# A change to a kernel

A Trainium2 kernel in Tile. Each change is traced through the code before it is run; then its result is given, and at the end why.

## The kernel

This version passes the check below.

~~~python
from contextlib import ExitStack
import numpy as np
import concourse.bass as bass
import concourse.tile as tile
from concourse import mybir
from concourse.masks import make_identity
from concourse._compat import with_exitstack
F32 = mybir.dt.float32
BF16 = mybir.dt.bfloat16
I32 = mybir.dt.int32
AF = mybir.ActivationFunctionType
ALU = mybir.AluOpType
AX = mybir.AxisListType
PSUM = bass.MemoryType.PSUM
P = 128
IB = 512
TB = IB // P
WB = 2 * IB
OWN = 704
LN_EPS = 1e-5
ALPHA = 0.2
E_MAX = 60.0
GAP = 64.0
@with_exitstack
def adj_resnorm_d4(ctx: ExitStack, tc: tile.TileContext, x_in, xT_in, adj, adjT, w0g, w0gT, a0, w1a, b1a,
                   w1b, b1b, w2, w2T, att_src, att_dst, b2, w3s, w3n, out):
    nc = tc.nc
    N, F = x_in.shape
    NT = N // P
    NB = N // IB
    NW = N // WB
    HID = w1a.shape[2]
    HH = HID // P
    H = att_src.shape[1]
    FO = F // H
    const = ctx.enter_context(tc.tile_pool(name="const", bufs=1))
    state = ctx.enter_context(tc.tile_pool(name="state", bufs=1))
    small = ctx.enter_context(tc.tile_pool(name="small", bufs=3))
    def load_const(src, shape, name):
        t = const.tile(shape, F32, name=name)
        nc.scalar.dma_start(t, src)
        return t
    x = state.tile([P, NT, F], F32, name="x")
    xT = state.tile([P, N], F32, name="xT")
    W0T = load_const(w0gT, [P, F], "W0T")
    A0 = load_const(a0, [P, 2], "A0")
    W0 = load_const(w0g, [P, F], "W0")
    for g in range(NB):
        nc.scalar.dma_start(xT[:, g * IB:(g + 1) * IB], xT_in[:, g * IB:(g + 1) * IB])
    B1A = load_const(b1a, [P, HH], "B1A")
    B1B = load_const(b1b, [P, 1], "B1B")
    W2 = load_const(w2, [P, F], "W2")
    ATS = load_const(att_src.rearrange("o h f -> (h f) o"), [P, 1], "ATS")
    ATD = load_const(att_dst.rearrange("o h f -> (h f) o"), [P, 1], "ATD")
    B2R = load_const(b2.to_broadcast([P, F]), [P, F], "B2R")
    W2S = const.tile([P, F + H], F32, name="W2S")
    nc.scalar.dma_start(W2S[:, 0:F], w2T)
    W3 = const.tile([P, 2, F], F32, name="W3")
    nc.scalar.dma_start(W3[:, 0, :], w3n)
    nc.scalar.dma_start(W3[:, 1, :], w3s)
    nc.scalar.dma_start(x, x_in.rearrange("(t p) f -> p t f", p=P))
    ident = const.tile([P, P], F32, name="ident")
    make_identity(nc, ident)
    nc.gpsimd.tensor_tensor(W3[:, 1, :], W3[:, 1, :], ident, ALU.add)
    ones = const.tile([P, 1], F32, name="ones")
    nc.vector.memset(ones, 1.0)
    rdeg = const.tile([P, NT], F32, name="rdeg")
    mv = const.tile([P, NT, 2], F32, name="mv")
    es = const.tile([P, NT, H], F32, name="es")
    cs = const.tile([P, NT, H], F32, name="cs")
    flag = const.tile([1, 1], I32, name="flag")
    def chunk(pool, src, ib, c):
        t = pool.tile([P, TB, IB], F32, name="chunk")
        nc.sync.dma_start(
            t, src[c * IB:(c + 1) * IB, ib * IB:(ib + 1) * IB].rearrange("(k p) i -> p k i", p=P))
        return t
    def transpose4(pool, name, src):
        p = pool.tile([P, TB, P], F32, name=name)
        for k in range(TB):
            nc.tensor.transpose(p[:, k, :], src(k), ident)
        return p
    def stats(r, t):
        st = small.tile([P, 6], F32, name="st")
        nc.vector.bn_stats(st, r)
        nc.vector.bn_aggr(mv[:, t, :], st)
    def normalize(r, g, on_act=False):
        tb = slice(g * TB, (g + 1) * TB)
        s = small.tile([P, TB], F32, name="rstd")
        nc.vector.tensor_scalar_add(s, mv[:, tb, 1], LN_EPS)
        nc.scalar.activation(s, s, AF.Sqrt)
        nc.vector.reciprocal(s, s)
        if on_act:
            m = small.tile([P, TB], F32, name="mean")
            nc.vector.scalar_tensor_tensor(m, mv[:, tb, 0], -1.0, s, op0=ALU.mult, op1=ALU.mult)
        for k in range(TB):
            if on_act:
                nc.scalar.activation(r[:, k, :], r[:, k, :], AF.Identity, bias=m[:, k:k + 1], scale=s[:, k:k + 1])
            else:
                nc.vector.tensor_scalar(r[:, k, :], r[:, k, :], mv[:, g * TB + k, 0:1], s[:, k:k + 1],
                                        op0=ALU.subtract, op1=ALU.mult)
    def normalize_x(g, pool, name):
        normalize(x[:, g * TB:(g + 1) * TB, :], g)
        p = transpose4(pool, name, lambda k: x[:, g * TB + k, :])
        nc.scalar.copy(xT[:, g * IB:(g + 1) * IB], p.rearrange("p k i -> p (k i)"))
    def layer0_general(ps_acc, ps_tr, ps_mm):
        nc.scalar.dma_start(xT, xT_in)
        nc.scalar.dma_start(x, x_in.rearrange("(t p) f -> p t f", p=P))
        with tc.tile_pool(name="g0", bufs=1) as l0:
            hw = state.tile([P, NT, F], F32, name="hw", tag="v")
            ep = l0.tile([P, N], F32, name="ep")
            em = l0.tile([P, N], F32, name="em")
            with tc.tile_pool(name="g0a", bufs=2) as l0a, tc.tile_pool(name="g0ld", bufs=4) as ld:
                u = l0a.tile([P, NT, 2], F32, name="u", bufs=1)
                for g in range(NB):
                    blk = slice(g * IB, (g + 1) * IB)
                    pT = ps_acc.tile([P, IB], F32, name="pacc")
                    nc.tensor.matmul(pT, W0, xT[:, blk], start=True, stop=True)
                    hwT = l0a.tile([P, IB], F32, name="hwT")
                    nc.scalar.copy(hwT, pT)
                    pn = ps_mm.tile([P, TB, F], F32, name="pmm")
                    for k in range(TB):
                        nc.tensor.matmul(pn[:, k, :], xT[:, g * IB + k * P:g * IB + (k + 1) * P], W0,
                                         start=True, stop=True)
                    nc.vector.tensor_copy(hw[:, g * TB:(g + 1) * TB, :], pn)
                    pu = ps_tr.tile([P, TB, 2], F32, name="ptr")
                    for k in range(TB):
                        nc.tensor.matmul(pu[:, k, :], hwT[:, k * P:(k + 1) * P], A0, start=True, stop=True)
                    nc.vector.tensor_copy(u[:, g * TB:(g + 1) * TB, :], pu)
                up = l0a.tile([P, NT, 2, 3], BF16, name="up", bufs=1)
                un = l0a.tile([P, NT, 2, 3], BF16, name="un", bufs=1)
                for part in range(3):
                    nc.vector.tensor_copy(up[:, :, :, part], u)
                    if part < 2:
                        nc.vector.tensor_sub(u, u, up[:, :, :, part])
                for s in range(2):
                    nc.vector.tensor_copy(un[:, :, s, :], up[:, :, 1 - s, :])
                sel = l0a.tile([6, 2, P], F32, name="sel", bufs=1)
                nc.vector.memset(sel, 0.0)
                nc.vector.memset(sel[0:3, 0, :], 1.0)
                nc.vector.tensor_scalar(sel[:, 1, :], sel[:, 0, :], -1.0, 1.0, op0=ALU.mult, op1=ALU.add)
                for ib in range(NB):
                    pe = ps_acc.tile([6, IB], F32, name="pacc")
                    for c in range(NB):
                        a = chunk(ld, adjT, ib, c)
                        pos = l0a.tile([P, TB, IB], BF16, name="pos")
                        neg = l0a.tile([P, TB, IB], BF16, name="neg")
                        nc.vector.tensor_scalar(pos, a, 0.0, None, op0=ALU.is_gt)
                        nc.vector.tensor_scalar(neg, a, 0.0, None, op0=ALU.is_lt)
                        for k in range(TB):
                            jt = c * TB + k
                            nc.tensor.matmul(pe, up[:, jt].rearrange("p s t -> p (s t)"), pos[:, k, :],
                                             start=jt == 0, stop=False)
                            nc.tensor.matmul(pe, un[:, jt].rearrange("p s t -> p (s t)"), neg[:, k, :],
                                             start=False, stop=jt == NT - 1)
                    parts = l0a.tile([6, IB], F32, name="parts")
                    nc.scalar.copy(parts, pe)
                    for s, e in ((0, ep), (1, em)):
                        pb = ps_mm.tile([P, IB], F32, name="pmm")
                        nc.tensor.matmul(pb, sel[:, s, :], parts, start=True, stop=True)
                        blk = e[:, ib * IB:(ib + 1) * IB]
                        nc.scalar.copy(blk, pb)
                        nc.vector.scalar_tensor_tensor(blk, blk, ALPHA, blk, op0=ALU.mult, op1=ALU.max)
                lo = l0a.tile([P, 2], F32, name="lo", bufs=1)
                nc.vector.tensor_reduce(lo[:, 0:1], ep, AX.X, ALU.min)
                nc.vector.tensor_reduce(lo[:, 1:2], em, AX.X, ALU.min)
                nc.vector.tensor_tensor(lo[:, 0:1], lo[:, 0:1], lo[:, 1:2], ALU.min)
                for e in (ep, em):
                    nc.vector.tensor_scalar(e, e, lo[:, 0:1], GAP, op0=ALU.subtract, op1=ALU.add)
            with tc.tile_pool(name="g0r", bufs=2) as l0r:
                for t in range(NT):
                    a = l0r.tile([P, N], F32, name="arow")
                    nc.sync.dma_start(a, adj[t * P:(t + 1) * P, :])
                    s = l0r.tile([P, N], F32, name="s")
                    m = small.tile([P, 1], F32, name="m")
                    mq = small.tile([P, 4], F32, name="mq")
                    nc.vector.scalar_tensor_tensor(s, a, 0.0, ep, op0=ALU.is_gt, op1=ALU.mult)
                    for h in range(4):
                        q = slice(h * N // 4, (h + 1) * N // 4)
                        sn = l0r.tile([P, N // 4], F32, name="sn")
                        nc.vector.scalar_tensor_tensor(sn, a[:, q], 0.0, em[:, q], op0=ALU.is_lt, op1=ALU.mult)
                        nc.vector.tensor_tensor_reduce(s[:, q], s[:, q], sn, 1.0, 0.0, ALU.add, ALU.max,
                                                       accum_out=mq[:, h:h + 1])
                    nc.vector.tensor_reduce(m, mq, AX.X, ALU.max)
                    nc.vector.tensor_scalar_mul(m, m, -1.0)
                    z = small.tile([P, 1], F32, name="zr")
                    nc.scalar.activation(s, s, AF.Exp, bias=m, accum_out=z)
                    nc.vector.reciprocal(z, z)
                    nc.vector.tensor_mul(s, s, a)
                    gT = l0r.tile([P, NT, P], F32, name="gT", bufs=1)
                    po = ps_acc.tile([P, F], F32, name="pacc")
                    for g in range(NB):
                        p = transpose4(ps_tr, "ptr", lambda k: s[:, (g * TB + k) * P:(g * TB + k + 1) * P])
                        nc.scalar.copy(gT[:, g * TB:(g + 1) * TB, :], p)
                    for jt in range(NT):
                        nc.tensor.matmul(po, gT[:, jt, :], hw[:, jt, :], start=jt == 0, stop=jt == NT - 1)
                    nc.vector.scalar_tensor_tensor(x[:, t, :], po, z, x[:, t, :], op0=ALU.mult, op1=ALU.add)
                    stats(x[:, t, :], t)
            for g in range(NB):
                normalize_x(g, ps_tr, "ptr")
    def layer0(ld, ps_acc, ps_tr, ps_mm):
        with tc.tile_pool(name="l0", bufs=1) as l0, tc.tile_pool(name="l0w", bufs=2) as l0w, \
                tc.tile_pool(name="ps_den", bufs=2, space=PSUM) as ps_den:
            hw = state.tile([P, NT, F], F32, name="hw", tag="v")
            numT = state.tile([P, N], F32, name="numT", tag="yn")
            u = l0.tile([P, NT, 2], F32, name="u")
            both = l0.tile([P, NT, 32], BF16, name="both")
            xp = l0.tile([P, NT, 32], BF16, name="xp")
            e = l0.tile([P, NT], F32, name="e")
            xe = l0.tile([P, NT], F32, name="xe")
            den = l0.tile([P, NT], F32, name="den")
            bad = l0.tile([P, NB * NB + 2], F32, name="bad")
            sel = l0.tile([P, 2], F32, name="sel")
            nc.vector.memset(both, 0.0)
            nc.vector.memset(xp, 0.0)
            for col in range(2):
                nc.vector.tensor_reduce(sel[:, col:col + 1],
                                        ident.rearrange("p (q c) -> p q c", q=4)[:, :, 3 * col:3 * col + 3],
                                        AX.XY, ALU.add)
            def split3(dst, col, v):
                for part in range(3):
                    nc.vector.tensor_copy(dst[:, :, col + part], v)
                    if part < 2:
                        nc.vector.tensor_sub(v, v, dst[:, :, col + part])
            WA = l0.tile([P, F + 2], F32, name="WA")
            pw = ps_mm.tile([P, 2], F32, name="pmm")
            nc.tensor.matmul(pw, W0T, A0, start=True, stop=True)
            nc.vector.tensor_copy(WA[:, 0:F], W0)
            nc.vector.tensor_copy(WA[:, F:F + 2], pw)
            for g in range(NB):
                tb = slice(g * TB, (g + 1) * TB)
                for half in range(2):
                    two = slice(g * TB + 2 * half, g * TB + 2 * half + 2)
                    pn = ps_mm.tile([P, 2, F + 2], F32, name="pmm")
                    for k in range(2):
                        t = g * TB + 2 * half + k
                        nc.tensor.matmul(pn[:, k, :], xT[:, t * P:(t + 1) * P], WA, start=True, stop=True)
                    nc.vector.tensor_copy(u[:, two, :], pn[:, :, F:F + 2])
                    nc.scalar.copy(hw[:, two, :], pn[:, :, 0:F])
                split3(both[:, tb, :], 0, u[:, tb, 0])
            def masks(a):
                pos = l0w.tile([P, TB, IB], BF16, name="pos", bufs=4)
                nc.vector.tensor_scalar(pos, a, 0.0, None, op0=ALU.is_gt)
                return pos
            def edge_sums(pe, pos, j, wgt, first, last):
                for k in range(TB):
                    nc.tensor.matmul(pe[32 * k:32 * k + 32, :], wgt[:, j * TB + k, :], pos[:, k, :],
                                     start=first, stop=last)
            def columns(pe):
                parts = l0w.tile([P, IB], F32, name="parts")
                nc.scalar.copy(parts, pe)
                pc = ps_tr.tile([P, TB, 2], F32, name="ptr")
                for k in range(TB):
                    nc.tensor.matmul(pc[:, k, :], parts[:, k * P:(k + 1) * P], sel, start=True, stop=True)
                return pc
            def product(p, j, a, first, last):
                for k in range(TB):
                    nc.tensor.matmul(p, hw[:, j * TB + k, :], a[:, k, :], start=first and k == 0,
                                     stop=last and k == TB - 1)
            def diagonal(i, p, pe, a, pos):
                product(p, i, a, i == 0, True)
                edge_sums(pe, pos, i, xp, True, True)
                nc.scalar.copy(numT[:, i * IB:(i + 1) * IB], p)
                tb = slice(i * TB, (i + 1) * TB)
                nc.vector.tensor_add(den[:, tb], columns(pe)[:, :, 1], den[:, tb])
            rest = None
            for i in range(NB):
                tb = slice(i * TB, (i + 1) * TB)
                p = ps_acc.tile([P, IB], F32, name="pacc")
                pe = ps_den.tile([P, IB], F32, name="pden")
                order = list(range(i + 1, NB)) + list(range(i)) + [i]
                for n, j in enumerate(order):
                    a = chunk(ld, adjT, i, j)
                    pos = masks(a)
                    edge_sums(pe, pos, j, both, n == 0, n == NB - 1)
                    junk = l0w.tile([P, TB, IB], BF16, name="junk", bufs=1)
                    nc.scalar.activation(junk, a, AF.Relu, scale=-1.0, accum_out=bad[:, i * NB + n:i * NB + n + 1])
                    if n == 1 and rest:
                        diagonal(*rest)
                    if j < i:
                        product(p, j, a, j == 0, False)
                sums = columns(pe)
                nc.vector.tensor_copy(e[:, tb], sums[:, :, 0])
                nc.vector.tensor_copy(den[:, tb], sums[:, :, 1])
                nc.vector.scalar_tensor_tensor(e[:, tb], e[:, tb], ALPHA, e[:, tb], op0=ALU.mult, op1=ALU.max)
                nc.vector.tensor_scalar(xe[:, tb], e[:, tb], -E_MAX, E_MAX, op0=ALU.max, op1=ALU.min)
                nc.scalar.activation(xe[:, tb], xe[:, tb], AF.Exp)
                nc.vector.tensor_mul(hw[:, tb, :], hw[:, tb, :], xe[:, tb][:, :, None].to_broadcast([P, TB, F]))
                split3(xp[:, tb, :], 3, xe[:, tb])
                nc.vector.tensor_copy(both[:, tb, 3:6], xp[:, tb, 3:6])
                rest = (i, p, pe, a, pos)
            last = NB * NB
            nc.vector.tensor_reduce(bad[:, last:last + 1], e, AX.X, ALU.max)
            nc.vector.tensor_scalar(bad[:, last:last + 1], bad[:, last:last + 1], E_MAX, None, op0=ALU.is_gt)
            nc.vector.tensor_reduce(bad[:, last + 1:last + 2], e, AX.X, ALU.min)
            nc.vector.tensor_scalar(bad[:, last + 1:last + 2], bad[:, last + 1:last + 2], -E_MAX, None, op0=ALU.is_lt)
            def finish(i):
                tb = slice(i * TB, (i + 1) * TB)
                z = small.tile([P, TB], F32, name="z")
                nc.vector.tensor_scalar_max(z, den[:, tb], 1e-27)
                nc.vector.reciprocal(z, z)
                nc.vector.scalar_tensor_tensor(z, den[:, tb], 0.0, z, op0=ALU.is_gt, op1=ALU.mult)
                q = transpose4(ps_tr, "ptr", lambda k: numT[:, (i * TB + k) * P:(i * TB + k + 1) * P])
                for k in range(TB):
                    t = i * TB + k
                    nc.vector.scalar_tensor_tensor(x[:, t, :], q[:, k, :], z[:, k:k + 1], x[:, t, :],
                                                   op0=ALU.mult, op1=ALU.add)
                    stats(x[:, t, :], t)
                normalize_x(i, ps_tr, "ptr")
            finished = []
            todo = [NB - 1]
            for i in range(NB - 1):
                tb = slice(i * TB, (i + 1) * TB)
                p = ps_acc.tile([P, IB], F32, name="pacc")
                pe = ps_den.tile([P, IB], F32, name="pden")
                for j in range(i + 1, NB):
                    a = chunk(ld, adjT, i, j)
                    edge_sums(pe, masks(a), j, xp, j == i + 1, j == NB - 1)
                    product(p, j, a, j == i + 1, j == NB - 1)
                    if rest:
                        diagonal(*rest)
                        rest = None
                    elif todo:
                        finished.append(todo.pop())
                        finish(finished[-1])
                blk = numT[:, i * IB:(i + 1) * IB]
                nc.vector.tensor_add(blk, p, blk)
                nc.vector.tensor_add(den[:, tb], columns(pe)[:, :, 1], den[:, tb])
                todo.append(i)
            for i in todo:
                finish(i)
                finished.append(i)
            total = small.tile([P, 2], F32, name="total")
            nc.vector.tensor_reduce(total[:, 0:1], bad, AX.X, ALU.add)
            nc.vector.tensor_scalar(total[:, 1:2], total[:, 0:1], 0.0, None, op0=ALU.not_equal)
            pb = ps_mm.tile([1, 2], F32, name="pmm")
            nc.tensor.matmul(pb, ones, total, start=True, stop=True)
            nc.vector.tensor_copy(flag, pb[:, 1:2])
        return finished
    def network(usual):
        with ExitStack() as whole:
            enter = lambda **kw: whole.enter_context(tc.tile_pool(reuse_waits="tile", **kw))
            l1_pools = ExitStack()
            with ExitStack() as first, ExitStack() as l1h_pool:
                ps_acc, ps_tr, ps_mm = [first.enter_context(tc.tile_pool(name=n, bufs=2, space=PSUM, reuse_waits="tile"))
                                        for n in ("ps_acc", "ps_tr", "ps_mm")]
                if not usual:
                    layer0_general(ps_acc, ps_tr, ps_mm)
                    finished = list(range(NB))
                ld = enter(name="ld", bufs=6)
                if usual:
                    finished = layer0(ld, ps_acc, ps_tr, ps_mm)
                dv = state.tile([96, N], BF16, name="dv")
                selD = state.tile([96, H, P], BF16, name="selD")
                l1 = l1_pools.enter_context(tc.tile_pool(name="l1", bufs=1, reuse_waits="tile"))
                l1w = l1_pools.enter_context(tc.tile_pool(name="l1w", bufs=2, reuse_waits="tile"))
                l1h = l1h_pool.enter_context(tc.tile_pool(name="l1h", bufs=1, reuse_waits="tile"))
                W1A = l1h.tile([P, 3, HID], F32, name="W1A")
                nc.scalar.dma_start(W1A, w1a.rearrange("k p f -> p k f"))
                W1B = l1h.tile([P, 3 * HH, F], F32, name="W1B")
                nc.scalar.dma_start(W1B, w1b.rearrange("k (h p) f -> p (k h) f", p=P))
                def elu(dst, p, bias):
                    r = l1w.tile([P, IB], F32, name="elu_r")
                    n = l1w.tile([P, IB], F32, name="elu_n")
                    nc.scalar.activation(r, p, AF.Relu, bias=bias)
                    nc.vector.tensor_scalar(n, p, bias, 0.0, op0=ALU.add, op1=ALU.min)
                    nc.scalar.activation(n, n, AF.Exp)
                    nc.vector.scalar_tensor_tensor(dst, n, -1.0, r, op0=ALU.add, op1=ALU.add)
                def propagate(stationary, order=range(NB), look=None):
                    for ib in range(NB):
                        p = ps_acc.tile([P, IB], F32, name="pacc")
                        for n, c in enumerate(order):
                            a = chunk(ld, adjT, ib, c)
                            if look:
                                look(a, n == 0)
                            for k in range(TB):
                                nc.tensor.matmul(p, stationary(c * TB + k), a[:, k, :], start=n == 0 and k == 0,
                                                 stop=n == NB - 1 and k == TB - 1)
                        yield ib, slice(ib * IB, (ib + 1) * IB), p
                t1 = state.tile([P, NT, F], F32, name="t1", tag="yn")
                t1T = l1.tile([P, N], F32, name="t1T", tag="t1T")
                hT = l1h.tile([P, HH, N], F32, name="hT")
                wd = l1h.tile([P, HH, F], F32, name="wd")
                nc.vector.tensor_sub(wd, W1B[:, 0:HH, :], W1B[:, 2 * HH:3 * HH, :])
                w2x = l1h.tile([P, HH, F], F32, name="w2x")
                nc.vector.tensor_scalar_mul(w2x, W1B[:, 2 * HH:3 * HH, :], 2.0)
                dsum = l1h.tile([P, IB], F32, name="dsum")
                def degree(a, first_one):
                    s = l1h.tile([P, 2, IB], F32, name="dhalf")
                    nc.vector.tensor_add(s, a[:, 0:2, :], a[:, 2:4, :])
                    if first_one:
                        nc.vector.tensor_add(dsum, s[:, 0, :], s[:, 1, :])
                    else:
                        nc.vector.tensor_add(dsum, dsum, s[:, 0, :])
                        nc.vector.tensor_add(dsum, dsum, s[:, 1, :])
                for ib, blk, p in propagate(lambda jt: x[:, jt, :], finished, degree):
                    nc.scalar.copy(t1T[:, blk], p)
                    pd = ps_mm.tile([P, TB], F32, name="pmm")
                    for k in range(TB):
                        nc.tensor.matmul(pd[:, k:k + 1], dsum[:, k * P:(k + 1) * P], ones, start=True, stop=True)
                    nc.vector.tensor_scalar_max(rdeg[:, ib * TB:(ib + 1) * TB], pd, 1.0)
                    q = transpose4(ps_tr, "ptr", lambda k: t1T[:, (ib * TB + k) * P:(ib * TB + k + 1) * P])
                    nc.vector.tensor_copy(t1[:, ib * TB:(ib + 1) * TB, :], q)
                nc.vector.reciprocal(rdeg, rdeg)
                v = state.tile([P, NT, F], F32, name="v")
                for ib, blk, p in propagate(lambda jt: t1[:, jt, :]):
                    t2T = l1w.tile([P, IB], F32, name="t2T")
                    nc.vector.scalar_tensor_tensor(t2T, p, 2.0, xT[:, blk], op0=ALU.mult, op1=ALU.subtract)
                    for hh in range(HH):
                        ph = ps_mm.tile([P, IB], F32, name="pmm")
                        for k, r in enumerate((xT[:, blk], t1T[:, blk], t2T)):
                            nc.tensor.matmul(ph, W1A[:, k, hh * P:(hh + 1) * P], r, start=k == 0, stop=k == 2)
                        elu(hT[:, hh, blk], ph, B1A[:, hh:hh + 1])
                    q = ps_tr.tile([P, TB, F], F32, name="ptr")
                    for k in range(TB):
                        for hh in range(HH):
                            nc.tensor.matmul(q[:, k, :], hT[:, hh, (ib * TB + k) * P:(ib * TB + k + 1) * P],
                                             w2x[:, hh, :], start=hh == 0, stop=hh == HH - 1)
                    nc.vector.tensor_copy(v[:, ib * TB:(ib + 1) * TB, :], q)
                w = state.tile([P, NT, F], F32, name="w", tag="yn")
                h0T = l1.tile([P, N], F32, name="h0T", tag="t1T")
                for ib, blk, p in propagate(lambda jt: v[:, jt, :]):
                    lvT = l1w.tile([P, IB], F32, name="t2T")
                    nc.scalar.copy(lvT, p)
                    q = ps_tr.tile([P, TB, F], F32, name="ptr")
                    for k in range(TB):
                        nc.tensor.matmul(q[:, k, :], lvT[:, k * P:(k + 1) * P], ident, start=True, stop=False)
                        for hh in range(HH):
                            nc.tensor.matmul(q[:, k, :], hT[:, hh, (ib * TB + k) * P:(ib * TB + k + 1) * P],
                                             W1B[:, HH + hh, :], start=False, stop=hh == HH - 1)
                    nc.vector.tensor_copy(w[:, ib * TB:(ib + 1) * TB, :], q)
                    ph = ps_mm.tile([P, IB], F32, name="pmm")
                    for hh in range(HH):
                        nc.tensor.matmul(ph, wd[:, hh, :], hT[:, hh, blk], start=hh == 0, stop=hh == HH - 1)
                    nc.scalar.copy(h0T[:, blk], ph)
            ps_d = enter(name="ps_d", bufs=1, space=PSUM)
            ps_nd = enter(name="ps_nd", bufs=1, space=PSUM)
            ps_p = enter(name="ps_p", bufs=1, space=PSUM)
            ps_x = enter(name="ps_x", bufs=1, space=PSUM)
            hc = state.tile([P, NT, H, FO], F32, name="hc", tag="v")
            y = xT.rearrange("p (t f) -> p t f", f=F)
            att = l1.tile([P, 2, H], F32, name="att")
            nc.vector.memset(att, 0.0)
            for h in range(H):
                hp = slice(h * FO, (h + 1) * FO)
                nc.vector.tensor_copy(att[hp, 0, h:h + 1], ATS[hp, :])
                nc.vector.tensor_copy(att[hp, 1, h:h + 1], ATD[hp, :])
            WD = l1.tile([P, 96], F32, name="WD")
            nc.vector.memset(WD, 0.0)
            pw = ps_x.tile([P, 2, H], F32, name="px")
            nc.tensor.matmul(pw, W2, att.rearrange("p s h -> p (s h)"), start=True, stop=True)
            nc.vector.tensor_copy(W2S[:, F:F + H], pw[:, 0, :])
            for part in range(3):
                nc.vector.tensor_copy(WD[:, 32 * part:32 * part + H], pw[:, 1, :])
            rows = small.tile([96, H], F32, name="rows")
            nc.vector.tensor_reduce(rows, ident[0:96, :].rearrange("p (q c) -> p c q", q=4)[:, 0:H, 0:3], AX.X, ALU.add)
            nc.vector.tensor_copy(selD, rows[:, :, None].to_broadcast([96, H, P]))
            def sources_and_targets(ib):
                blk = slice(ib * IB, (ib + 1) * IB)
                for half in range(2):
                    two = slice(ib * TB + 2 * half, ib * TB + 2 * half + 2)
                    pn = ps_x.tile([P, 2, F + H], F32, name="px")
                    for k in range(2):
                        t = ib * TB + 2 * half + k
                        nc.tensor.matmul(pn[:, k, :], xT[:, t * P:(t + 1) * P], W2S, start=True, stop=True)
                    nc.scalar.activation(cs[:, two, :], pn[:, :, F:F + H], AF.Exp, scale=0.2)
                    nc.scalar.activation(es[:, two, :], pn[:, :, F:F + H], AF.Exp, scale=0.8)
                    for k in range(2):
                        t = ib * TB + 2 * half + k
                        nc.vector.tensor_mul(hc[:, t], pn[:, k, 0:F].rearrange("p (h f) -> p h f", f=FO),
                                             cs[:, t, :][:, :, None].to_broadcast([P, H, FO]))
                pd = ps_x.tile([96, IB], F32, name="px")
                nc.tensor.matmul(pd, WD, xT[:, blk], start=True, stop=True)
                d = l1w.tile([96, IB], F32, name="elu_r")
                nc.scalar.activation(d, pd, AF.Exp, scale=-0.8)
                nc.vector.tensor_copy(dv[:, blk], d)
                nc.vector.tensor_sub(d, d, dv[:, blk])
                nc.vector.tensor_copy(dv[32:64, blk], d[32:64, :])
                nc.vector.tensor_copy(dv[64:96, blk], d[64:96, :])
                nc.vector.tensor_sub(d[64:96, :], d[64:96, :], dv[64:96, blk])
                nc.vector.tensor_copy(dv[64:96, blk], d[64:96, :])
                tb = slice(ib * TB, (ib + 1) * TB)
                nc.gpsimd.tensor_tensor(x[:, tb, :], x[:, tb, :], B2R[:, None, :].to_broadcast([P, TB, F]), ALU.add)
            def weights(nt, head, den):
                return cs[:, nt, head:head + 1].to_broadcast([P, FO]) if den else hc[:, nt, head, :]
            def attention(l2w, bufs, mp, hp):
                D = []
                for h in range(2):
                    d = ps_d.tile([P, 2, IB], F32, name=f"d{h}")
                    for mb in range(2):
                        nc.tensor.matmul(d[:, mb, :], selD[:, 2 * hp + h, :],
                                         dv[:, mp * WB + mb * IB:mp * WB + (mb + 1) * IB], start=True, stop=True)
                    D.append(d.rearrange("p b i -> p (b i)"))
                num = ps_nd.tile([P, IB], F32, name="num")
                den = ps_nd.tile([P, IB], F32, name="den")
                def product(acc, nt, r, is_den):
                    for h in range(2):
                        for mb in range(2):
                            q = 32 * (2 * h + mb)
                            nc.tensor.matmul(acc[q:q + 32, :], weights(nt, 2 * hp + h, is_den),
                                             r[:, h, mb * IB:(mb + 1) * IB], start=nt == 0, stop=nt == NT - 1)
                late = []
                for nt in range(NT):
                    if nt % 2 == 0:
                        a2t = ld.tile([P, 2, WB], F32, name="chunk")
                        nc.sync.dma_start(a2t, adj[nt * P:(nt + 2) * P, mp * WB:(mp + 1) * WB]
                                          .rearrange("(k p) i -> p k i", p=P))
                    a = a2t[:, nt % 2, :]
                    sq = l2w.tile([P, OWN], F32, name="sq", bufs=2)
                    nc.scalar.activation(sq, a[:, 0:OWN], AF.Square)
                    tau = l2w.tile([P, 2, WB], F32, name="tau", bufs=bufs)
                    tau2 = l2w.tile([P, 2, WB], F32, name="tau2", bufs=bufs)
                    E = lambda h: es[:, nt, 2 * hp + h:2 * hp + h + 1]
                    for h in range(2):
                        nc.vector.scalar_tensor_tensor(tau[:, h, :], D[h], E(h), a, op0=ALU.max, op1=ALU.mult)
                    nc.vector.scalar_tensor_tensor(tau2[:, 0, 0:OWN], D[0][:, 0:OWN], E(0), sq,
                                                   op0=ALU.max, op1=ALU.mult)
                    nc.gpsimd.tensor_tensor(tau2[:, 0, OWN:WB], tau[:, 0, OWN:WB], a[:, OWN:WB], ALU.mult)
                    nc.gpsimd.tensor_tensor(tau2[:, 1, :], tau[:, 1, :], a, ALU.mult)
                    product(den, nt, tau, True)
                    late.append((nt, tau2))
                    if len(late) > 1:
                        product(num, *late.pop(0), False)
                    yield
                product(num, *late.pop(0), False)
                nd = l2w.tile([P, 2, IB], F32, name="nd")
                nc.scalar.copy(nd[:, 1, :], den)
                nc.scalar.copy(nd[:, 0, :], num)
                q = transpose4(ps_x, "px", lambda k: nd[:, 1, k * P:(k + 1) * P])
                rd = small.tile([P, TB, 4], F32, name="rd")
                nc.vector.reciprocal(rd, q.rearrange("p k (g f) -> p k g f", f=FO)[:, :, :, 0])
                q = transpose4(ps_x, "px", lambda k: nd[:, 0, k * P:(k + 1) * P])
                z = l2w.tile([P, TB, 2, 2, FO], F32, name="z")
                nc.vector.tensor_mul(z.rearrange("p k h b f -> p (k h b) f"), q.rearrange("p k (g f) -> p (k g) f", f=FO),
                                     rd.rearrange("p k g -> p (k g)")[:, :, None].to_broadcast([P, TB * 4, FO]))
                for mb in range(2):
                    xb = x[:, (2 * mp + mb) * TB:(2 * mp + mb + 1) * TB, 2 * hp * FO:(2 * hp + 2) * FO]
                    xb = xb.rearrange("p k (h f) -> p k h f", f=FO)
                    eng = nc.vector if mp == NW - 1 and hp == 1 else nc.gpsimd
                    eng.tensor_tensor(xb, z[:, :, :, mb, :], xb, ALU.add)
            def layer3_block(j):
                tb = slice(j * TB, (j + 1) * TB)
                for t in range(j * TB, (j + 1) * TB):
                    stats(x[:, t, :], t)
                normalize(x[:, tb, :], j, on_act=True)
                q = transpose4(ps_x, "px", lambda k: x[:, j * TB + k, :])
                xb = l2w.tile([P, TB, P], F32, name="xb")
                nc.scalar.copy(xb, q)
                for half in range(2):
                    two = slice(j * TB + 2 * half, j * TB + 2 * half + 2)
                    q = ps_x.tile([P, 2, 2, F], F32, name="px")
                    for k in range(2):
                        nc.tensor.matmul(q[:, k].rearrange("p s f -> p (s f)"), xb[:, 2 * half + k, :],
                                         W3.rearrange("p s f -> p (s f)"), start=True, stop=True)
                    nc.scalar.copy(y[:, two, :], q[:, :, 0, :])
                    nc.scalar.copy(x[:, two, :], q[:, :, 1, :])
            def layer3_product(mp):
                for ib in range(NB):
                    blk = slice(ib * IB, (ib + 1) * IB)
                    last = mp == NW - 1
                    p = (ps_nd.tile([P, IB], F32, name="num") if last and ib % 2 else ps_p.tile([P, IB], F32, name="pp"))
                    for c in range(2):
                        a = chunk(ld, adjT, ib, 2 * mp + c)
                        for k in range(TB):
                            nc.tensor.matmul(p, y[:, (2 * mp + c) * TB + k, :], a[:, k, :],
                                             start=c == 0 and k == 0, stop=c == 1 and k == TB - 1)
                            if k < TB - 1:
                                yield
                        if c == 0:
                            yield
                    if mp == 0:
                        nc.scalar.copy(acc3[:, blk], p)
                    else:
                        nc.vector.tensor_add(acc3[:, blk], p, acc3[:, blk])
                    if last:
                        layer3_out(ib)
                    yield
            def layer3_out(ib):
                q = transpose4(ps_x, "px", lambda k: acc3[:, (ib * TB + k) * P:(ib * TB + k + 1) * P])
                o = l2w.tile([P, TB, F], F32, name="o", bufs=2)
                for k in range(TB):
                    t = ib * TB + k
                    nc.vector.scalar_tensor_tensor(o[:, k, :], q[:, k, :], rdeg[:, t:t + 1], x[:, t, :],
                                                   op0=ALU.mult, op1=ALU.add)
                    stats(o[:, k, :], t)
                normalize(o, ib)
                nc.scalar.dma_start(out[ib * IB:(ib + 1) * IB, :].rearrange("(k p) f -> p k f", p=P), o)
            with tc.tile_pool(name="l2a", bufs=1, reuse_waits="tile") as l2a:
                first_pass = attention(l2a, 2, 0, 0)
                ready = done = 0
                for ib in range(NB):
                    blk = slice(ib * IB, (ib + 1) * IB)
                    tb = slice(ib * TB, (ib + 1) * TB)
                    p = ps_p.tile([P, IB], F32, name="pp")
                    for c in range(NB):
                        a = chunk(ld, adjT, ib, c)
                        for k in range(TB):
                            nc.tensor.matmul(p, w[:, c * TB + k, :], a[:, k, :], start=c == 0 and k == 0,
                                             stop=c == NB - 1 and k == TB - 1)
                        if ib >= 2 and done < ready and (c % 2 or ready - done > TB):
                            next(first_pass)
                            done += 1
                    oT = l1w.tile([P, IB], F32, name="t2T")
                    nc.vector.tensor_add(oT, p, h0T[:, blk])
                    elu(oT, oT, B1B)
                    q = transpose4(ps_x, "px", lambda k: oT[:, k * P:(k + 1) * P])
                    nc.vector.tensor_add(x[:, tb, :], q, x[:, tb, :])
                    for t in range(ib * TB, (ib + 1) * TB):
                        stats(x[:, t, :], t)
                    normalize_x(ib, ps_x, "px")
                    sources_and_targets(ib)
                    ready += TB
                for _ in first_pass:
                    pass
            l1_pools.close()
            l2w = enter(name="l2w", bufs=1)
            acc3 = state.tile([P, N], F32, name="acc3", tag="yn")
            pieces = iter(())
            for mp in range(NW):
                for hp in range(H // 2):
                    if (mp, hp) != (0, 0):
                        for _ in attention(l2w, 3, mp, hp):
                            next(pieces, None)
                for _ in pieces:
                    pass
                for j in (2 * mp, 2 * mp + 1):
                    layer3_block(j)
                pieces = layer3_product(mp)
            for _ in pieces:
                pass
    network(True)
    with tc.If(nc.values_load(flag[0:1, 0:1], min_val=0, max_val=P) != 0):
        network(False)
def kernel(x, adj, L0_gnn_W, L0_gnn_a, L1_gnn_W0, L1_gnn_b0, L1_gnn_W1, L1_gnn_b1, L2_gnn_weight,
           L2_gnn_att_src, L2_gnn_att_dst, L2_gnn_bias, L3_gnn_W_self, L3_gnn_W_neigh):
    import concourse.bacc as bacc
    from concourse.bass_utils import run_bass_kernel_spmd
    x, adj = np.asarray(x), np.asarray(adj)
    column_blocks = lambda v: np.asarray(v).reshape(-1, P).T
    host = {
        "x": x, "xT": x.T, "adj": adj, "adjT": adj.T,
        "w0g": L0_gnn_W, "w0gT": np.asarray(L0_gnn_W).T, "a0": column_blocks(L0_gnn_a),
        "w1a": L1_gnn_W0, "b1a": column_blocks(L1_gnn_b0), "w1b": L1_gnn_W1, "b1b": column_blocks(L1_gnn_b1),
        "w2": L2_gnn_weight, "w2T": np.asarray(L2_gnn_weight).T, "att_src": L2_gnn_att_src,
        "att_dst": L2_gnn_att_dst, "b2": np.asarray(L2_gnn_bias)[None, :], "w3s": L3_gnn_W_self, "w3n": L3_gnn_W_neigh,
    }
    nc = bacc.Bacc("TRN2", target_bir_lowering=False, num_devices=1)
    arrays, args = {}, []
    for name, value in host.items():
        v = np.ascontiguousarray(value)
        arrays[f"in_{name}"] = v
        args.append(nc.dram_tensor(f"in_{name}", v.shape, mybir.dt.from_np(v.dtype), kind="ExternalInput").ap())
    args.append(nc.dram_tensor("out_0", x.shape, mybir.dt.from_np(x.dtype), kind="ExternalOutput").ap())
    with tile.TileContext(nc) as tc:
        adj_resnorm_d4(tc, *args)
    r = run_bass_kernel_spmd(nc, [arrays], core_ids=[0])
    return r.results[0]["out_0"]
~~~

## The check

Each version is built for the chip and then run in the instruction-level simulator with its race detector on. The run must end, and the outputs must be finite and agree with the reference within bounds. A version can fail by a data race, a semaphore race, a deadlock, NaN or inf, wrong values, a read of memory that it has not written, or a refusal by the build. The simulator fills memory that was never written with NaN and refuses most reads of bytes that still belong to an earlier tile. Tile gives a tile its slot at its first write; tiles of one tag take their slots in the order in which the code first writes them, while other ready work may be reordered; a deadlock over slots is found when the kernel is built.

## Change 1, to the kernel above

~~~diff
--- before.py
+++ after.py
@@ -58,7 +58,6 @@
     W3 = const.tile([P, 2, F], F32, name="W3")
     nc.scalar.dma_start(W3[:, 0, :], w3n)
     nc.scalar.dma_start(W3[:, 1, :], w3s)
-    nc.scalar.dma_start(x, x_in.rearrange("(t p) f -> p t f", p=P))
     ident = const.tile([P, P], F32, name="ident")
     make_identity(nc, ident)
     nc.gpsimd.tensor_tensor(W3[:, 1, :], W3[:, 1, :], ident, ALU.add)
@@ -69,10 +68,9 @@
     es = const.tile([P, NT, H], F32, name="es")
     cs = const.tile([P, NT, H], F32, name="cs")
     flag = const.tile([1, 1], I32, name="flag")
-    def chunk(pool, src, ib, c):
-        t = pool.tile([P, TB, IB], F32, name="chunk")
-        nc.sync.dma_start(
-            t, src[c * IB:(c + 1) * IB, ib * IB:(ib + 1) * IB].rearrange("(k p) i -> p k i", p=P))
+    def chunk(pool, src, ib, c, name="chunk"):
+        t = pool.tile([P, TB, IB], F32, name=name)
+        nc.sync.dma_start(t, src[ib, c])
         return t
     def transpose4(pool, name, src):
         p = pool.tile([P, TB, P], F32, name=name)
@@ -169,7 +167,7 @@
             with tc.tile_pool(name="g0r", bufs=2) as l0r:
                 for t in range(NT):
                     a = l0r.tile([P, N], F32, name="arow")
-                    nc.sync.dma_start(a, adj[t * P:(t + 1) * P, :])
+                    nc.sync.dma_start(a.rearrange("p (w i) -> p w i", w=NW), adj[:, t // 2, :, t % 2, :].rearrange("w p i -> p w i"))
                     s = l0r.tile([P, N], F32, name="s")
                     m = small.tile([P, 1], F32, name="m")
                     mq = small.tile([P, 4], F32, name="mq")
@@ -199,6 +197,7 @@
                 normalize_x(g, ps_tr, "ptr")
     def layer0(ld, ps_acc, ps_tr, ps_mm):
         with tc.tile_pool(name="l0", bufs=1) as l0, tc.tile_pool(name="l0w", bufs=2) as l0w, \
+                tc.tile_pool(name="l0k", bufs=3) as l0k, \
                 tc.tile_pool(name="ps_den", bufs=2, space=PSUM) as ps_den:
             hw = state.tile([P, NT, F], F32, name="hw", tag="v")
             numT = state.tile([P, N], F32, name="numT", tag="yn")
@@ -262,22 +261,48 @@
                 nc.scalar.copy(numT[:, i * IB:(i + 1) * IB], p)
                 tb = slice(i * TB, (i + 1) * TB)
                 nc.vector.tensor_add(den[:, tb], columns(pe)[:, :, 1], den[:, tb])
+            def above(i, kept):
+                p = ps_acc.tile([P, IB], F32, name="pacc")
+                pe = ps_mm.tile([P, IB], F32, name="pmm")
+                for n, (j, a) in enumerate(kept):
+                    edge_sums(pe, masks(a), j, xp, n == 0, n == len(kept) - 1)
+                    product(p, j, a, n == 0, n == len(kept) - 1)
+                blk = numT[:, i * IB:(i + 1) * IB]
+                nc.vector.tensor_add(blk, p, blk)
+                tb = slice(i * TB, (i + 1) * TB)
+                nc.vector.tensor_add(den[:, tb], columns(pe)[:, :, 1], den[:, tb])
             rest = None
+            kept = {}
             for i in range(NB):
                 tb = slice(i * TB, (i + 1) * TB)
-                p = ps_acc.tile([P, IB], F32, name="pacc")
+                p = None
                 pe = ps_den.tile([P, IB], F32, name="pden")
                 order = list(range(i + 1, NB)) + list(range(i)) + [i]
+                kept[i], known = [], []
                 for n, j in enumerate(order):
-                    a = chunk(ld, adjT, i, j)
+                    if i < j <= i + 2:
+                        a = chunk(l0k, adjT, i, j, f"keep{j - i}")
+                        kept[i].append((j, a))
+                    else:
+                        a = chunk(ld, adjT, i, j)
+                    own = a
                     pos = masks(a)
                     edge_sums(pe, pos, j, both, n == 0, n == NB - 1)
                     junk = l0w.tile([P, TB, IB], BF16, name="junk", bufs=1)
                     nc.scalar.activation(junk, a, AF.Relu, scale=-1.0, accum_out=bad[:, i * NB + n:i * NB + n + 1])
                     if n == 1 and rest:
                         diagonal(*rest)
+                        if i >= 3:
+                            above(i - 3, kept.pop(i - 3))
+                    if j <= i and p is None and n > 0:
+                        p = ps_acc.tile([P, IB], F32, name="pacc")
                     if j < i:
+                        known.append((j, a))
+                    while n > 0 and known:
+                        j, a = known.pop(0)
                         product(p, j, a, j == 0, False)
+                if i == 4:
+                    tc.keep_in_program_order(nc.sync.dma_start(x, x_in.rearrange("(t p) f -> p t f", p=P)))
                 sums = columns(pe)
                 nc.vector.tensor_copy(e[:, tb], sums[:, :, 0])
                 nc.vector.tensor_copy(den[:, tb], sums[:, :, 1])
@@ -287,7 +312,7 @@
                 nc.vector.tensor_mul(hw[:, tb, :], hw[:, tb, :], xe[:, tb][:, :, None].to_broadcast([P, TB, F]))
                 split3(xp[:, tb, :], 3, xe[:, tb])
                 nc.vector.tensor_copy(both[:, tb, 3:6], xp[:, tb, 3:6])
-                rest = (i, p, pe, a, pos)
+                rest = (i, p, pe, own, pos)
             last = NB * NB
             nc.vector.tensor_reduce(bad[:, last:last + 1], e, AX.X, ALU.max)
             nc.vector.tensor_scalar(bad[:, last:last + 1], bad[:, last:last + 1], E_MAX, None, op0=ALU.is_gt)
@@ -307,25 +332,32 @@
                     stats(x[:, t, :], t)
                 normalize_x(i, ps_tr, "ptr")
             finished = []
-            todo = [NB - 1]
-            for i in range(NB - 1):
+            todo = []
+            late = [lambda: diagonal(*rest), lambda: above(NB - 3, kept[NB - 3]), lambda: above(NB - 2, kept[NB - 2])]
+            late_done = [[NB - 1], [NB - 3], [NB - 2]]
+            for i in range(NB - 3):
                 tb = slice(i * TB, (i + 1) * TB)
-                p = ps_acc.tile([P, IB], F32, name="pacc")
-                pe = ps_den.tile([P, IB], F32, name="pden")
-                for j in range(i + 1, NB):
+                p = None
+                for j in range(i + 3, NB):
                     a = chunk(ld, adjT, i, j)
-                    edge_sums(pe, masks(a), j, xp, j == i + 1, j == NB - 1)
-                    product(p, j, a, j == i + 1, j == NB - 1)
-                    if rest:
-                        diagonal(*rest)
-                        rest = None
+                    if p is None:
+                        p = ps_acc.tile([P, IB], F32, name="pacc")
+                        pe = ps_den.tile([P, IB], F32, name="pden")
+                    edge_sums(pe, masks(a), j, xp, j == i + 3, j == NB - 1)
+                    product(p, j, a, j == i + 3, j == NB - 1)
+                    if i == 0 and j == i + 3:
+                        late.pop(0)()
+                        todo += late_done.pop(0)
                     elif todo:
-                        finished.append(todo.pop())
+                        finished.append(todo.pop(0))
                         finish(finished[-1])
                 blk = numT[:, i * IB:(i + 1) * IB]
                 nc.vector.tensor_add(blk, p, blk)
                 nc.vector.tensor_add(den[:, tb], columns(pe)[:, :, 1], den[:, tb])
                 todo.append(i)
+                if late:
+                    late.pop(0)()
+                    todo += late_done.pop(0)
             for i in todo:
                 finish(i)
                 finished.append(i)
@@ -502,8 +534,7 @@
                 for nt in range(NT):
                     if nt % 2 == 0:
                         a2t = ld.tile([P, 2, WB], F32, name="chunk")
-                        nc.sync.dma_start(a2t, adj[nt * P:(nt + 2) * P, mp * WB:(mp + 1) * WB]
-                                          .rearrange("(k p) i -> p k i", p=P))
+                        nc.sync.dma_start(a2t, adj[mp, nt // 2])
                     a = a2t[:, nt % 2, :]
                     sq = l2w.tile([P, OWN], F32, name="sq", bufs=2)
                     nc.scalar.activation(sq, a[:, 0:OWN], AF.Square)
@@ -635,9 +666,11 @@
     import concourse.bacc as bacc
     from concourse.bass_utils import run_bass_kernel_spmd
     x, adj = np.asarray(x), np.asarray(adj)
+    def blocks(v, rows, cols):
+        return v.reshape(v.shape[0] // rows, rows // P, P, v.shape[1] // cols, cols).transpose(3, 0, 2, 1, 4)
     column_blocks = lambda v: np.asarray(v).reshape(-1, P).T
     host = {
-        "x": x, "xT": x.T, "adj": adj, "adjT": adj.T,
+        "x": x, "xT": x.T, "adj": blocks(adj, 2 * P, 2 * IB), "adjT": blocks(adj.T, IB, IB),
         "w0g": L0_gnn_W, "w0gT": np.asarray(L0_gnn_W).T, "a0": column_blocks(L0_gnn_a),
         "w1a": L1_gnn_W0, "b1a": column_blocks(L1_gnn_b0), "w1b": L1_gnn_W1, "b1b": column_blocks(L1_gnn_b1),
         "w2": L2_gnn_weight, "w2T": np.asarray(L2_gnn_weight).T, "att_src": L2_gnn_att_src,
~~~

### Trace

1. The hunks, in order.
 - The early `nc.scalar.dma_start(x, ...)` is removed. It wrote the state tile `x`.
 - `chunk` gains a `name` argument (the tag) and reads `src[ib, c]`.
 - `arow` in `layer0_general` reads the five-dimensional `adj`.
 - Pool `l0k` (bufs=3) is added in `layer0`, with tags `keep1` and `keep2`.
 - `above` is added. It uses tags `pacc`, `pmm`, `pos`, `parts` and `ptr`, and updates `numT` and `den`.
 - The first pass keeps two chunks per row block, allocates `p` late, queues products in `known`, and loads `x` at `i == 4` on the sync queue.
 - `rest` carries `own`. The second pass starts at `i + 3`, with `late`, `late_done` and `todo`.
 - `a2t` reads `adj[mp, nt // 2]`. The host builds `blocks(...)`.

2. Shapes. `acc[q:q + 32, :]` with `q = 32 * (2 * h + mb)` gives FO=32, and F=128, so H=4. N is not printed. `if i == 4` and WB=1024 make NB even and at least 6. N=4096 (NB=8, NT=32, NW=4) is used for the hand runs. The steps below that reach i=3 hold for NB=6 also.

3. Does the new layout keep the same elements? `blocks(adj.T, IB, IB)` reshapes to [N/512, 4, 128, N/512, 512] and transposes by (3,0,2,1,4) to [column block, row block, p, k, i]. `src[ib, c]` is then [128, 4, 512] with row c*512 + k*128 + p, which is what the old rearrange gave. `blocks(adj, 2 * P, 2 * IB)` gives [w, row pair, p, k, i]. `adj[mp, nt // 2]` is [128, 2, 1024] with row nt*128 + k*128 + p for even nt. For `arow`, t=5 takes pair 2, k=1, hence row 640 + p, and its w blocks fill `a` in column order. These all agree.

4. Is there room for `l0k`? In bytes per partition at N=4096:
 - state: x, xT, v and yn 4×16384, dv 8192, selD 1024, giving 74752.
 - const: about 5760. small: about 1056.
 - ld: 6×8192 = 49152.
 - l0: 256+2048+2048+3×128+288+32+544 = 5600.
 - l0w: pos 16384, parts 4096, junk 4096, giving 24576.
 - l0k: 2 tags × 3 × 8192 = 49152.

 The sum is 210048. The Trainium skill's SBUF page leaves about 208 KiB after the descriptor scratch. It fits with about 2,800 bytes over. PSUM stays at four pools of two banks, eight in all.

5. Who writes `x` before its first read? In `layer0` only `finish` touches `x`, and `finish` is called after the first pass, while the load is at i=4 inside it. Tile orders that read after the DMA. The general path reloads `x` itself. The body of `tc.keep_in_program_order` is left out, so nothing is concluded about it.

6. First pass, i=0: order 1..7,0. j=1 goes to `keep1` and j=2 to `keep2`. At j=0, n=7, `p` is allocated and `own` is that chunk. i=1: order 2..7,0,1. At n=1 `diagonal(0)` starts and stops its own group. At j=0 the product starts with `j == 0`. i=7: n=0 only queues (0, a). At n=1 `p` is made and both products run in order. Rebinding `j, a` in the `while` does no harm, because `rest` takes `own` and the loop reassigns j.

7. Does `above(i - 3, ...)` read ready values? At i=3 it needs `xp` and scaled `hw` for j=1 and 2, both written by the end of i=2. `numT` block 0 and `den` block 0 come from `diagonal(0)` in i=1. The values are ready.

8. Now the slots of `keep1`. The tag has three. Its tiles are (0,1) at i=0, (1,2) at i=1, (2,3) at i=2 and (3,4) at i=3. The fourth is requested at i=3, n=0 by `a = chunk(l0k, adjT, i, j, f"keep{j - i}")`. Who has let go of a slot by then? Each earlier tile is read again in `above`: `edge_sums(pe, masks(a), j, xp, ...)` and `product(p, j, a, ...)`. The first `above` is under `if n == 1 and rest:` with `if i >= 3:`, so it is at i=3, n=1, after the fourth request in the code. None is free yet.

9. Can reordering rescue it, by running `above(0)` before the DMA of (3,4)? Its other inputs are ready by step 7. It must, however, write a new mask: `masks(a)` makes a tile of tag `pos`. Tiles of one tag are first written in the order in which the code writes them. At i=3 the order of `pos` is:
 - n=0: the mask of `keep1` (3,4), by `pos = masks(a)`.
 - n=1: the mask of `keep2` (3,5), also before the `if`.
 - then the masks of (0,1) and (0,2) inside `above(0)`.

 The mask of (3,4) reads `a`, so it needs the DMA into (3,4), which needs a `keep1` slot. The earliest slot comes free after `above(0)` has masked (0,1), and that mask may not be written before the mask of (3,4).

10. Do four `pos` buffers loosen this? No. Their number sets how many masks can be live, not the order of first writes. Could (1,2) or (2,3) be released earlier? They are read in `above(1)` at i=4 and `above(2)` at i=5, which are later still. `keep2` has the same shape: (3,5) is its fourth tile, requested at i=3, n=1 before the block with `above`. So the cycle is closed: mask of (3,4) → DMA of (3,4) → release of (0,1) → mask of (0,1) → mask of (3,4). It depends on no timing.

11. The remaining places. Second pass, NB=8: the first trip (i=0, j=3) runs `diagonal(7)` and j=4 finishes block 7. After i=0 come todo 0 and `above(5)`; after i=1 come 1 and `above(6)`. The last trip, i=4, has only j=7. `finished` becomes 7,0,5,1,6,2,3,4, all eight. Each column block gets diagonal, lower, kept and far parts once. The `pacc` order in the first pass is rest, above, new `p`, each read out before the third needs a slot. No second fault appears here.

12. Weighing: layout, values and space close. The one finding is the slot cycle of `keep1` against the order of `pos` at i=3, n=0, met on every schedule and found when the kernel is built. The forecast is a deadlock. What remains open is mainly the unseen scheduling helper.

Verdict before the run: it deadlocks (chance of passing: 10 in 100).

### Result

The version deadlocked.

~~~text
DeadlockException: Deadlock detected!
Tile keep1_623 (needed by I-624, InstDMACopy from kernel.py::73) is waiting for a slot of tag 'keep1' (without tag= or offset=, a tile's tag is its name) of pool 'l0k' (bufs=3); all of that tag's slots are held by keep1_274, keep1_375, keep1_497.
Tile keep2_633 (needed by I-634, InstDMACopy from kernel.py::73) is waiting for a slot of tag 'keep2' (without tag= or offset=, a tile's tag is its name) of pool 'l0k' (bufs=3); all of that tag's slots are held by keep2_284, keep2_385, keep2_507.
Tile chunk_852 (needed by I-853, InstDMACopy from kernel.py::73) is waiting for a slot of tag 'chunk' (without tag= or offset=, a tile's tag is its name) of pool 'ld' (bufs=6); all of that tag's slots are held by chunk_691, chunk_701, chunk_711, chunk_726, chunk_740, chunk_754.
If the tiles on a line above must be live at the same time, raise bufs= for their tag or give some of them another tag.
  line 686, in kernel: with tile.TileContext(nc) as tc:
~~~

## Trying a fix

Steps 8 to 10 found this fault: keep1_623 is the fourth `keep1` tile, keep2_633 the fourth `keep2` tile, and the three holders named for each wait for `above`. The `chunk` line likely follows from the stalled masks. The fix here puts `above(i - 3, ...)` ahead of iteration i's fetches and masks.

~~~diff
--- before.py
+++ after.py
@@ -280,4 +280,6 @@
                 order = list(range(i + 1, NB)) + list(range(i)) + [i]
                 kept[i], known = [], []
+                if i >= 3:
+                    above(i - 3, kept.pop(i - 3))
                 for n, j in enumerate(order):
                     if i < j <= i + 2:
@@ -293,6 +295,4 @@
                     if n == 1 and rest:
                         diagonal(*rest)
-                        if i >= 3:
-                            above(i - 3, kept.pop(i - 3))
                     if j <= i and p is None and n > 0:
                         p = ps_acc.tile([P, IB], F32, name="pacc")
~~~

The masks of (0,1) and (0,2) now precede those of (3,4) and (3,5), so three slots per keep tag suffice. The inputs of `above(i - 3)` are written by the end of iteration i - 1. `pacc` holds the pending product and the one in `above`, which is two. No space is added. The remaining risks are the four `pos` slots, one of them held for `rest` a little longer, the tight SBUF total and the unseen ordering helper. Chance of passing: 85 in 100.

The patched version passed the check.

The pass confirms that placing `above(i - 3, ...)` ahead of iteration i's fetches removes the cycle with `bufs=3`; the patched version was not run on a chip. It cures the fault and keeps the whole change. It gives up one thing: from i=3 on, the first two blocks' edge sums no longer precede `above` in the code. The fetch of (i, i + 2) waits for a product that needs iteration i - 1's scaled `hw`; three `keep2` slots already required that wait in change 1.

## Why change 1 failed

The deciding rule comes from the check's text: tiles of one tag are first written in the order of the code, so a mask of tag `pos` cannot overtake an earlier one, and reordering cannot rescue a release that depends on it. Before the change no block was kept over several iterations: only the chunk in `rest` crossed into the next one, and it took one of the six slots of `ld`.

On a chip. The build stops while the instructions are being ordered, so no program exists and nothing reaches a chip.

The trace in hindsight. The forecast was right. Steps 8, 9 and 10 decided it, and they hold. Step 4's 210048 bytes and step 11's finish order 7,0,5,1,6,2,3,4 hold for the assumed N=4096. Step 5 left `tc.keep_in_program_order` open because its body is left out; the patched version keeps that call, so it was no obstacle there. The pass also bears out step 11's finding of no second fault.

To carry over. When tiles are kept across loop trips, check whether the read that frees the oldest comes in code before the request for one tile more than `bufs`. If it comes after, see whether a tag shared by both sides, as `pos` is here, fixes that order.
